# A change to a kernel

A Trainium2 kernel in raw Bass. Each change is traced through the code before it is run; then its result is given, and at the end why.

## The inputs

From the reference program:

~~~python
kernel_name = 'mk_conv_seq_d2_conv_nchw192_r2_a106ce'
~~~

The reference program's inputs, by name, type and shape:

~~~text
x: float32 [4, 96, 128, 128]
L0_conv_w1: float32 [24, 96]
L0_conv_gamma: float32 [24]
L0_conv_beta: float32 [24]
L0_conv_running_mean: float32 [24]
L0_conv_running_var: float32 [24]
L0_conv_w2: float32 [864, 24]
L0_conv_b2: float32 [864]
L0_conv_bias: float32 [96]
L1_conv_beta: float32 [96]
L1_conv_gamma: float32 [96, 96]
~~~

## The kernel

This version passes the check below.

~~~python
from contextlib import ExitStack
import numpy as np
import concourse.bass as bass
from concourse import mybir
F32 = mybir.dt.float32
BF16 = mybir.dt.bfloat16
ALU = mybir.AluOpType
ACT = mybir.ActivationFunctionType
AX = mybir.AxisListType
BN_EPS = 1e-5
OFFSET = 2.0 ** -18
PEDESTAL = OFFSET ** 2
BETA_BOUND = (1e-6 + PEDESTAL) ** 0.5
GAMMA_BOUND = PEDESTAL ** 0.5
def steps(text):
    return tuple((w.rstrip("0123456789"), int(w[len(w.rstrip("0123456789")):] or 0)) for w in text.split())
ACT_STEPS = tuple(map(steps, (
    "rsqrt0 square2 base rsqrt1 rsqrt2 ahead0 pool2 rsqrt3 ahead1 pool3",
    "rsqrt0 square2 base rsqrt1 rsqrt2 ahead0 pool4 rsqrt3 ahead1 pool5",
    "rsqrt0 square2 base rsqrt1 rsqrt2 hidden taps ahead0 rsqrt3 ahead1",
    "rsqrt0 square2 base rsqrt1 rsqrt2 ahead0 pool0 rsqrt3 ahead1 pool1")))
PE_STEPS = tuple(map(steps, (
    "den0 den1 den2 next den3 after",
    "den0 den1 den2 next den3 after",
    "den0 den1 den2 hidden next taps den3 after",
    "den0 den1 den2 next den3 after")))
SP_STEPS = tuple(map(steps, (
    "store0 move0 store1 move1 store2 move2 late5 store3",
    "store0 move0 store1 move1 load0 store2 move2 load1 store3",
    "store0 move0 store1 move1 load2 store2 move2 store3",
    "store0 move0 store1 move1 load3 store2 move2 load4 store3")))
POOL_STEPS = tuple(map(steps, (
    "scale0 square3 scale1 scale2 scale3",
    "scale0 square3 scale1 scale2 scale3",
    "scale0 square3 scale1 scale2 scale3",
    "scale0 square3 scale1 scale2 scale3")))
PACK = (("w1", 72), ("w2", 384), ("bias", 3), ("bn", 4), ("beta", 1), ("gamma", 96))
SLOTS = 3
QUARTERS = 4
UP_LEFT, UP, UP_RIGHT, LEFT = range(4)
TAPS = 4
TAP_AT = {UP_LEFT: (0, 0), UP: (0, 1), UP_RIGHT: (0, 2), LEFT: (1, 0)}
def conv_gdn(nc, x, par, biasrow, out):
    B, C, H, W = x.shape
    QR = H // QUARTERS
    CD = C // SLOTS
    P = C + CD
    ROWS, COLS = QR + 1, W + 1
    UR = 8
    UNITS = QR // UR
    N = UR * W
    BANK = 512
    G = P // TAPS
    BIAS_PARTS = 3
    CUT = QR // 2
    PIECES = [(h, s) for h in range(2) for s in range(SLOTS)]
    ACT_SLOT, PE_SLOTS = 1, (0, 2)
    CONVS = UNITS * SLOTS
    NORMS = UNITS * QUARTERS
    assert P == 128 and N % BANK == 0 and UNITS % 2 == 0
    ctx = ExitStack()
    with ctx:
        def sb(name, shape, dt=F32):
            return ctx.enter_context(nc.sbuf_tensor(name, shape, dt))
        def sem(name):
            return ctx.enter_context(nc.semaphore(name))
        ximg = sb("ximg", [P, 2, SLOTS, ROWS * COLS])
        y = sb("y", [P, 2, SLOTS, N])
        yd = sb("yd", [C, 2, N])
        sq = sb("sq", [C, QUARTERS, N])
        norm = sb("norm", [C, QUARTERS, N])
        pool_out = sb("pool_out", [P, 2, (QR - CUT + 1) * COLS], BF16)
        part = sb("part", [P, len(PIECES)])
        taps = sb("taps", [P, 2 * SLOTS * TAPS])
        diag = sb("diag", [P, 2, SLOTS, P])
        ident = sb("ident", [P, P])
        hid = sb("hid", [P, TAPS])
        bnw = sb("bnw", [P, 5])
        beta_e = sb("beta_e", [C, 1])
        gam_e = sb("gam_e", [C, C])
        par_s = sb("par_s", [P, par.shape[1]])
        w1r = sb("w1r", [P, SLOTS, TAPS, G])
        bias_f = sb("bias_f", [BIAS_PARTS * 32, 2, SLOTS * P])
        bias_b = sb("bias_b", [BIAS_PARTS * 32, SLOTS * P], BF16)
        bias_p = sb("bias_p", [BIAS_PARTS * 32, SLOTS, P], BF16)
        ones = sb("ones", [BIAS_PARTS * 32, BANK], BF16)
        at = 0
        cols = {}
        for name, n in PACK:
            cols[name] = par_s[:, at:at + n]
            at += n
        w1_s = cols["w1"].rearrange("p (s r) -> p s r", s=SLOTS)
        w2_s = cols["w2"].rearrange("p (s m) -> p s m", s=SLOTS)
        bias_s, bnp, beta_s, gam_s = cols["bias"], cols["bn"], cols["beta"][0:C], cols["gamma"][0:C]
        R = w1_s.shape[2]
        warm = sb("warm", [P, 1])
        acc = ctx.enter_context(nc.psum_tensor("acc", [P, 2, N], F32))
        den = ctx.enter_context(nc.psum_tensor("den", [P, 2, N], F32))
        hid_ps = den[:, 1, 0:1]
        taps_ps = den[:, 1, BANK:BANK + SLOTS * TAPS]
        par_loaded = sem("par_loaded")
        x_loaded = [sem(f"x_loaded{i}") for i in range(len(PIECES))]
        pads_zeroed = sem("pads_zeroed")
        ones_set = sem("ones_set")
        setup = sem("setup")
        setup_own = sem("setup_own")
        bn_root = sem("bn_root")
        consts_ready = sem("consts_ready")
        pooled_act = sem("pooled_act")
        pooled_dve = sem("pooled_dve")
        hid_summed = sem("hid_summed")
        hid_ready = sem("hid_ready")
        taps_summed = sem("taps_summed")
        taps_ready = sem("taps_ready")
        diag_ready = sem("diag_ready")
        ident_ready = sem("ident_ready")
        ident_zeroed = sem("ident_zeroed")
        bias_zeroed = sem("bias_zeroed")
        bias_loaded = sem("bias_loaded")
        bias_split = sem("bias_split")
        based_act = sem("based_act")
        based_pe = sem("based_pe")
        tap_added = sem("tap_added")
        convolved = sem("convolved")
        d_moved = [sem(f"d_moved{i}") for i in range(2)]
        squared = sem("squared")
        squared_d = sem("squared_d")
        summed = sem("summed")
        normed = sem("normed")
        warmed = sem("warmed")
        scaled = sem("scaled")
        stored = [sem(f"stored{g}") for g in range(QUARTERS)]
        def conv_no(b, u, s):
            return b * CONVS + (u * SLOTS + s)
        def norm_no(b, u, g):
            return b * NORMS + (u * QUARTERS + g)
        def unit_no(b, u):
            return b * UNITS + u
        def act_bases(b, u):
            return unit_no(b, u) + 1
        def pe_bases(b, u, s):
            return unit_no(b, u) * len(PE_SLOTS) + PE_SLOTS.index(s) + 1
        def above_zero(n):
            return not isinstance(n, int) or n > 0
        def img(b):
            if isinstance(b, int):
                return ximg[:, b % 2]
            return ximg[:, bass.ds(b % 2, 1)].rearrange("p o s n -> p (o s) n")
        def img_rows(b, s):
            return img(b)[:, s, :].rearrange("p (r c) -> p r c", c=COLS)
        def tap_in(b, u, s, tap):
            r, c = TAP_AT[tap]
            at = (r + u * UR) * COLS + c
            return img(b)[:, s, at:at + UR * COLS].rearrange("p (r c) -> p r c", c=COLS)[:, :, 0:W]
        def tap_w(b, s, tap):
            at = s * TAPS + tap
            if isinstance(b, int):
                at += (b % 2) * SLOTS * TAPS
                return taps[:, at:at + 1]
            return taps[:, bass.ds((b % 2) * (SLOTS * TAPS) + at, 1)]
        def piece_rows(h):
            return (0, CUT) if h == 0 else (CUT, ROWS)
        def in_rows(ap):
            return ap.rearrange("p (r c) -> p r c", c=W)
        def quarter(u, g):
            return y[0:C, u % 2, g] if g < SLOTS else yd[:, u % 2]
        def out_rows(b, u, g):
            r = g * QR + u * UR
            if isinstance(b, int):
                return out[b, :, r:r + UR, :].rearrange("c r w -> c (r w)")
            return out[bass.ds(b, 1), :, r:r + UR, :].rearrange("o c r w -> (o c) (r w)")
        def load_piece(sp, b, i):
            h, s = PIECES[i]
            r0, r1 = piece_rows(h)
            src = x[b] if isinstance(b, int) else x[bass.ds(b, 1)].rearrange("o c h w -> (o c) h w")
            top = max(r0, 1) if s == 0 else r0
            a = s * QR - 1
            sp.dma_start(img_rows(b, s)[0:C, top:r1, 1:COLS], src[:, a + top:a + r1, :]).then_inc(x_loaded[i], 16)
            a = SLOTS * QR - 1
            sp.dma_start(img_rows(b, s)[C:P, r0:r1, 1:COLS],
                         src[s * CD:(s + 1) * CD, a + r0:a + r1, :]).then_inc(x_loaded[i], 16)
        def move_d(sp, b, u, s):
            sp.wait_ge(convolved, conv_no(b, u, s) + 1)
            sp.dma_start(yd[s * CD:(s + 1) * CD, u % 2], y[C:P, u % 2, s]).then_inc(d_moved[u % 2], 16)
        def store(sp, b, u, g):
            sp.wait_ge(scaled, norm_no(b, u, g) + 1)
            sp.dma_start(out_rows(b, u, g), norm[:, g]).then_inc(stored[g], 16)
        def load_next(sp, b, i):
            h, s = PIECES[i]
            sp.wait_ge(convolved, conv_no(b, 2 * h + 1, s) + 1)
            sp.wait_ge(x_loaded[i], 32 * (b + 2))
            load_piece(sp, b + 2, i)
        def sp_unit(sp, b, u):
            nb, nu = (b, u + 1) if u < UNITS - 1 else (b + 1, 0)
            for what, g in SP_STEPS[u]:
                if what == "store":
                    store(sp, b, u, g)
                elif what == "move" and nb < B:
                    move_d(sp, nb, nu, g)
                elif what in ("load", "late"):
                    lb = b - 1 if what == "late" else b
                    if 0 <= lb < B - 2:
                        load_next(sp, lb, g)
        def pool_on_act(act, b, i, k):
            h, s = PIECES[i]
            r0, r1 = piece_rows(h)
            r0 = max(r0, 1)
            act.wait_ge(x_loaded[i], 32 * (b + 1))
            src = img(b)[:, s, r0 * COLS:r1 * COLS]
            n = k if isinstance(b, int) and b == 0 else (b - 1) * len(PIECES) + ACT_POOLS + k
            if above_zero(n - 1):
                act.wait_ge(pooled_act, n - 1)
            nc.scalar.activation(pool_out[:, k % 2, 0:(r1 - r0) * COLS], src, ACT.Copy,
                                 accum_out=part[:, i:i + 1]).then_inc(pooled_act, 1)
        def hidden(act, b):
            act.wait_ge(hid_summed, b + 1)
            for t in range(TAPS):
                rows = slice(t * G, (t + 1) * G)
                ins = nc.scalar.activation(hid[rows, t:t + 1], hid_ps[rows], ACT.Relu, bias=bnw[rows, 1:2], scale=bnw[rows, 0:1])
            ins.then_inc(hid_ready, 1)
        def read_taps(act, b):
            act.wait_ge(taps_summed, b + 1)
            if isinstance(b, int):
                dst = taps[:, (b % 2) * SLOTS * TAPS:(b % 2 + 1) * SLOTS * TAPS]
            else:
                dst = taps[:, bass.ds((b % 2) * (SLOTS * TAPS), SLOTS * TAPS)]
            nc.scalar.copy(dst, taps_ps).then_inc(taps_ready, 1)
            act.wait_ge(taps_ready, b + 1)
            for s in PE_SLOTS:
                dst = diag[:, b % 2, s] if isinstance(b, int) else diag[:, bass.ds(b % 2, 1), s].rearrange("p o m -> p (o m)")
                nc.scalar.activation(dst, ident[:, :], ACT.Copy, scale=tap_w(b, s, UP)).then_inc(diag_ready, 1)
        def base(act, b, u, s):
            n = conv_no(b, u, s)
            if above_zero(n - 1):
                act.wait_ge(tap_added, 2 * n - 2)
            nc.scalar.activation(in_rows(acc[:, n_parity(u, s)]), tap_in(b, u, s, UP), ACT.Identity,
                                 bias=bias_s[:, s:s + 1], scale=tap_w(b, s, UP)).then_inc(based_act, 1)
        def n_parity(u, s):
            return (u * SLOTS + s) % 2
        def square(act, b, u, g):
            if above_zero(unit_no(b, u)):
                act.wait_ge(summed, norm_no(b, u, g) - QUARTERS + 1)
            act.wait_ge(convolved, conv_no(b, u, g) + 1)
            nc.scalar.activation(sq[:, g], quarter(u, g), ACT.Square).then_inc(squared, 1)
        def d_count(b, u):
            return (b * (UNITS // 2) + (u // 2 + 1)) * (16 * SLOTS)
        def rsqrt(act, b, u, g):
            act.wait_ge(summed, norm_no(b, u, g) + 1)
            if above_zero(unit_no(b, u)):
                act.wait_ge(stored[g], unit_no(b, u) * 16)
            nc.scalar.activation(norm[:, g], den[0:C, g % 2], ACT.Abs_reciprocal_sqrt,
                                 bias=beta_e[:, 0:1]).then_inc(normed, 1)
        def act_unit(act, b, u, last, pools):
            nb, nu = (b, u + 1) if u < UNITS - 1 else (b + 1, 0)
            conv = not (last and u == UNITS - 1)
            for what, g in ACT_STEPS[u]:
                if what == "ahead" and conv:
                    square(act, nb, nu, g)
                elif what == "square":
                    square(act, b, u, g)
                elif what == "rsqrt":
                    rsqrt(act, b, u, g)
                elif what == "base" and conv:
                    base(act, nb, nu, ACT_SLOT)
                elif what == "pool" and pools:
                    pool_on_act(act, b + 2 if u == UNITS - 1 else b + 1, g, g)
                elif last:
                    continue
                elif what == "hidden":
                    hidden(act, b + 1)
                elif what == "taps":
                    read_taps(act, b + 1)
        def hidden_sums(pe, b):
            if b == 0:
                pe.wait_ge(pooled_dve, DVE_POOLS)
                pe.wait_ge(pooled_act, ACT_POOLS)
            else:
                pe.wait_ge(pooled_act, ACT_POOLS + b * len(PIECES))
                pe.wait_ge(normed, norm_no(b - 1, TAPS_UNIT, 1) + 1)
            for i, (h, s) in enumerate(PIECES):
                ins = nc.tensor.matmul(hid_ps, w1r[:, s].rearrange("p t g -> p (t g)"), part[:, i:i + 1],
                                       start=i == 0, stop=i == len(PIECES) - 1)
            ins.then_inc(hid_summed, 1)
        def tap_sums(pe, b):
            pe.wait_ge(hid_ready, b + 1)
            for s in range(SLOTS):
                at = BANK + s * TAPS
                ins = nc.tensor.matmul(den[:, 1, at:at + TAPS], w2_s[:, s], hid[:, :], start=True, stop=True)
            ins.then_inc(taps_summed, 1)
        def base_on_pe(pe, b, u, s):
            n = conv_no(b, u, s)
            pe.wait_ge(diag_ready, b * len(PE_SLOTS) + PE_SLOTS.index(s) + 1)
            if above_zero(n - 1):
                pe.wait_ge(tap_added, 2 * n - 2)
            rows = BANK // W
            src = tap_in(b, u, s, UP)
            for j in range(N // BANK):
                dst = acc[:, n_parity(u, s), j * BANK:(j + 1) * BANK]
                nc.tensor.matmul(dst, diag[:, b % 2, s], src[:, j * rows:(j + 1) * rows], start=True, stop=False)
                ins = nc.tensor.matmul(dst, bias_p[:, s], ones[:, :], start=False, stop=True)
            ins.then_inc(based_pe, 1)
        def denominators(pe, b, u, g, last=False):
            n = norm_no(b, u, g)
            if g < SLOTS:
                pe.wait_ge(squared, unit_no(b, u) * SLOTS + g + 1)
            else:
                pe.wait_ge(squared_d, unit_no(b, u) + 1)
            if above_zero(n - 1):
                pe.wait_ge(normed, n - 1)
            if not last and (u, g) == (TAPS_UNIT, 3):
                pe.wait_ge(taps_ready, b + 2)
            if n == 1:
                pe.wait_ge(taps_ready, 1)
            for j in range(0, N, BANK):
                ins = nc.tensor.matmul(den[0:C, g % 2, j:j + BANK], gam_e[:, :], sq[:, g, j:j + BANK], start=True, stop=True)
            ins.then_inc(summed, 1)
        def pe_unit(pe, b, u, last):
            nb, nu = (b, u + 1) if u < UNITS - 1 else (b + 1, 0)
            fb, fu = (nb, nu + 1) if nu < UNITS - 1 else (nb + 1, 0)
            for what, g in PE_STEPS[u]:
                if what == "den":
                    denominators(pe, b, u, g, last)
                elif what == "hidden" and not last:
                    hidden_sums(pe, b + 1)
                elif what == "taps" and not last:
                    tap_sums(pe, b + 1)
                elif what == "next" and nb < B:
                    base_on_pe(pe, nb, nu, PE_SLOTS[1])
                elif what == "after" and fb < B:
                    base_on_pe(pe, fb, fu, PE_SLOTS[0])
        def n_scaled(b, u, s):
            return norm_no(b, u, s) - 2 * QUARTERS + 1
        def sums(b, u, s):
            return in_rows(acc[:, n_parity(u, s)])
        def blocks_y(u, s):
            return in_rows(y[:, u % 2, s])
        def tap_up_left(dve, b, u, s):
            if s == ACT_SLOT:
                dve.wait_ge(based_act, act_bases(b, u))
            else:
                dve.wait_ge(based_pe, pe_bases(b, u, s))
            if (u, s) == (0, 0):
                dve.wait_ge(taps_ready, b + 1)
            nc.vector.scalar_tensor_tensor(out=sums(b, u, s), in0=tap_in(b, u, s, UP_LEFT), scalar=tap_w(b, s, UP_LEFT),
                                           in1=sums(b, u, s), op0=ALU.mult, op1=ALU.add).then_inc(tap_added, 1)
        def tap_up_right(dve, b, u, s):
            dve.wait_ge(tap_added, 2 * conv_no(b, u, s) + 1)
            if unit_no(b, u) >= 2:
                dve.wait_ge(scaled, n_scaled(b, u, s))
                dve.wait_ge(d_moved[u % 2], d_count(b, u) - 16 * SLOTS)
            nc.vector.scalar_tensor_tensor(out=blocks_y(u, s), in0=tap_in(b, u, s, UP_RIGHT), scalar=tap_w(b, s, UP_RIGHT),
                                           in1=sums(b, u, s), op0=ALU.mult, op1=ALU.add).then_inc(tap_added, 1)
        def tap_left(dve, b, u, s):
            dve.wait_ge(tap_added, 2 * conv_no(b, u, s) + 2)
            nc.vector.scalar_tensor_tensor(out=blocks_y(u, s), in0=tap_in(b, u, s, LEFT), scalar=tap_w(b, s, LEFT),
                                           in1=blocks_y(u, s), op0=ALU.mult, op1=ALU.add).then_inc(convolved, 1)
        def square_d(pool, b, u):
            pool.wait_ge(d_moved[u % 2], d_count(b, u))
            nc.gpsimd.tensor_tensor(sq[:, SLOTS], quarter(u, SLOTS), quarter(u, SLOTS), ALU.mult).then_inc(squared_d, 1)
        def scale(pool, b, u, g):
            pool.wait_ge(normed, norm_no(b, u, g) + 1)
            nc.gpsimd.tensor_tensor(norm[:, g], quarter(u, g), norm[:, g], ALU.mult).then_inc(scaled, 1)
        TAPS_UNIT = UNITS - 2
        POOL_ON_ACT = (0, 2, 4, 5)
        POOL_ON_DVE = (1, 3)
        ACT_POOLS, DVE_POOLS = len(POOL_ON_ACT), len(POOL_ON_DVE)
        block = ctx.enter_context(nc.Block())
        @block.sync
        def _(sp):
            sp.wait_ge(pads_zeroed, 1)
            for i in range(len(PIECES)):
                load_piece(sp, 0, i)
            for i in range(len(PIECES)):
                sp.wait_ge(x_loaded[i], 32)
                load_piece(sp, 1, i)
            for s in range(SLOTS):
                move_d(sp, 0, 0, s)
            for b in range(B):
                for u in range(UNITS):
                    sp_unit(sp, b, u)
            for g in range(QUARTERS):
                sp.wait_ge(stored[g], 16 * UNITS * B)
        @block.scalar
        def _(act):
            act.dma_start(par_s[:, :], par[:, :]).then_inc(par_loaded, 16)
            act.wait_ge(bias_zeroed, 1)
            for i in range(BIAS_PARTS):
                act.dma_start(bias_f[32 * i:32 * i + 1, 0], biasrow[:, :]).then_inc(bias_loaded, 16)
            act.wait_ge(ones_set, 1)
            nc.scalar.activation(warm[:, :], warm[:, :], ACT.Abs_reciprocal_sqrt).then_inc(warmed, 1)
            act.wait_ge(setup, 1)
            nc.scalar.activation(bnw[:, 3:4], bnw[:, 2:3], ACT.Abs_reciprocal_sqrt).then_inc(bn_root, 1)
            for k, i in enumerate(POOL_ON_ACT):
                pool_on_act(act, 0, i, k)
            act.wait_ge(consts_ready, 1)
            hidden(act, 0)
            act.wait_ge(ident_ready, 1)
            read_taps(act, 0)
            base(act, 0, 0, ACT_SLOT)
            pool_on_act(act, 1, 0, 0)
            pool_on_act(act, 1, 1, 1)
            square(act, 0, 0, 0)
            square(act, 0, 0, 1)
            for u in range(UNITS - 1):
                act_unit(act, 0, u, False, True)
            with act.Fori(1, B - 1) as b:
                act_unit(act, b - 1, UNITS - 1, False, True)
                for u in range(UNITS - 1):
                    act_unit(act, b, u, False, True)
            act_unit(act, B - 2, UNITS - 1, False, False)
            for u in range(UNITS):
                act_unit(act, B - 1, u, True, False)
        @block.tensor
        def _(pe):
            pe.wait_ge(consts_ready, 1)
            hidden_sums(pe, 0)
            tap_sums(pe, 0)
            pe.wait_ge(bias_split, 1)
            base_on_pe(pe, 0, 0, PE_SLOTS[0])
            base_on_pe(pe, 0, 0, PE_SLOTS[1])
            base_on_pe(pe, 0, 1, PE_SLOTS[0])
            for b in range(B):
                for u in range(UNITS):
                    pe_unit(pe, b, u, b == B - 1)
        @block.vector
        def _(dve):
            nc.vector.memset(warm[:, :], 1.0).then_inc(ones_set, 1)
            nc.vector.memset(hid[:, :], 0.0)
            nc.vector.memset(w1r[:, :], 0.0)
            nc.vector.memset(ones[:, :], 1.0)
            nc.vector.memset(bias_f[:, :], 0.0).then_inc(bias_zeroed, 1)
            dve.wait_ge(par_loaded, 16)
            nc.vector.tensor_scalar(bnw[:, 2:3], bnp[:, 3:4], BN_EPS, None, ALU.add).then_inc(setup, 1)
            step = [0]
            def chained(ins):
                step[0] += 1
                ins.then_inc(setup_own, 1)
                dve.wait_ge(setup_own, step[0])
            chained(nc.vector.tensor_scalar(gam_s, gam_s, GAMMA_BOUND, None, ALU.max))
            chained(nc.vector.tensor_tensor(gam_e[:, :], gam_s, gam_s, ALU.mult))
            chained(nc.vector.tensor_scalar(gam_e[:, :], gam_e[:, :], PEDESTAL, None, ALU.subtract))
            chained(nc.vector.tensor_scalar(beta_s, beta_s, BETA_BOUND, None, ALU.max))
            chained(nc.vector.tensor_tensor(beta_e[:, :], beta_s, beta_s, ALU.mult))
            chained(nc.vector.tensor_scalar(beta_e[:, :], beta_e[:, :], PEDESTAL, None, ALU.subtract))
            for t in range(TAPS):
                chained(nc.vector.tensor_copy(w1r[:, :, t, 0:R], w1_s))
            dve.wait_ge(bn_root, 1)
            v, r, q = bnw[:, 2:3], bnw[:, 3:4], bnw[:, 4:5]
            for _ in range(2):
                chained(nc.vector.tensor_tensor(q, r, r, ALU.mult))
                chained(nc.vector.tensor_tensor(q, q, v, ALU.mult))
                chained(nc.vector.tensor_scalar(q, q, -0.5, 1.5, ALU.mult, ALU.add))
                chained(nc.vector.tensor_tensor(r, r, q, ALU.mult))
            chained(nc.vector.tensor_tensor(r, r, bnp[:, 0:1], ALU.mult))
            chained(nc.vector.tensor_tensor(q, r, bnp[:, 2:3], ALU.mult))
            chained(nc.vector.tensor_tensor(bnw[:, 1:2], bnp[:, 1:2], q, ALU.subtract))
            nc.vector.tensor_scalar(bnw[:, 0:1], r, 1.0 / (H * W), None, ALU.mult).then_inc(consts_ready, 1)
            dve.wait_ge(bias_loaded, 16 * BIAS_PARTS)
            b_at, rest, part_b = bias_f[:, 0], bias_f[:, 1], bias_b[:, :]
            for i in range(BIAS_PARTS):
                chained(nc.vector.tensor_copy(part_b, b_at))
                row = slice(32 * i, 32 * i + 32)
                chained(nc.vector.tensor_copy(bias_p[row].rearrange("p s m -> p (s m)"), bias_b[row]))
                chained(nc.vector.tensor_tensor(rest, b_at, part_b, ALU.subtract))
                chained(nc.vector.tensor_copy(b_at, rest))
            nc.vector.tensor_copy(rest[:, 0:1], b_at[:, 0:1]).then_inc(bias_split, 1)
            for j in POOL_ON_DVE:
                h, s = PIECES[j]
                r0, r1 = piece_rows(h)
                r0 = max(r0, 1)
                dve.wait_ge(x_loaded[j], 32)
                nc.vector.reduce_sum(part[:, j:j + 1], img(0)[:, s, r0 * COLS:r1 * COLS], AX.X).then_inc(pooled_dve, 1)
            blocks = [(b, u, s) for b in range(B) for u in range(UNITS) for s in range(SLOTS)]
            for n, block_n in enumerate(blocks):
                tap_up_left(dve, *block_n)
                if n:
                    tap_left(dve, *blocks[n - 1])
                tap_up_right(dve, *block_n)
            tap_left(dve, *blocks[-1])
        @block.gpsimd
        def _(pool):
            nc.gpsimd.memset(ximg[:, :, :, :].rearrange("p b s (r c) -> p (b s r) c", c=COLS)[:, :, 0:1], 0.0)
            nc.gpsimd.memset(ximg[0:C, :, 0, 1:COLS], 0.0).then_inc(pads_zeroed, 1)
            nc.gpsimd.memset(ident[:, :], 0.0).then_inc(ident_zeroed, 1)
            pool.wait_ge(ident_zeroed, 1)
            nc.gpsimd.affine_select(out=ident[:, :], in_=ident[:, :], compare_op=ALU.not_equal, fill=1.0, base=0,
                                    pattern=[[-1, P]], channel_multiplier=1).then_inc(ident_ready, 1)
            with pool.Fori(0, B) as b:
                for u in range(UNITS):
                    for what, g in POOL_STEPS[u]:
                        if what == "scale":
                            scale(pool, b, u, g)
                        else:
                            square_d(pool, b, u)
_OUT = (4, 96, 128, 128)
def kernel(x, L0_conv_w1, L0_conv_gamma, L0_conv_beta, L0_conv_running_mean, L0_conv_running_var, L0_conv_w2,
           L0_conv_b2, L0_conv_bias, L1_conv_beta, L1_conv_gamma):
    import concourse.bacc as bacc
    from concourse.bass_utils import run_bass_kernel_spmd
    w1t, w2, gammat = np.asarray(L0_conv_w1).T, np.asarray(L0_conv_w2), np.asarray(L1_conv_gamma).T
    C, R = w1t.shape
    CD, G, taps = C // SLOTS, 128 // TAPS, w2.reshape(C, -1, R)
    def by_slots(a):
        return np.stack([np.concatenate([a, a[s * CD:(s + 1) * CD]]) for s in range(SLOTS)], 1)
    w2_rows = np.zeros((TAPS, G, C), np.float32)
    w2_rows[:, :R] = taps[:, :TAPS].transpose(1, 2, 0)
    w2_rows[:, R] = np.asarray(L0_conv_b2).reshape(C, -1)[:, :TAPS].T
    bn = np.zeros((TAPS, G, 4), np.float32)
    for i, a in enumerate((L0_conv_gamma, L0_conv_beta, L0_conv_running_mean, L0_conv_running_var)):
        bn[:, :R, i] = np.asarray(a)
    bn[:, R, 1] = 1.0
    bias = by_slots(np.asarray(L0_conv_bias).reshape(-1, 1))
    fields = {
        "w1": by_slots(w1t).reshape(128, -1),
        "w2": by_slots(w2_rows.reshape(128, C).T).transpose(2, 1, 0).reshape(128, -1),
        "bias": bias.reshape(128, SLOTS),
        "bn": bn.reshape(128, 4),
        "beta": np.pad(np.asarray(L1_conv_beta).reshape(-1, 1), ((0, CD), (0, 0))),
        "gamma": np.pad(gammat, ((0, CD), (0, 0))),
    }
    arrays = {
        "x": np.ascontiguousarray(x),
        "par": np.ascontiguousarray(np.concatenate([fields[name] for name, _ in PACK], 1)),
        "biasrow": np.ascontiguousarray(bias.reshape(128, SLOTS).T.reshape(1, -1)),
    }
    nc = bacc.Bacc("TRN2", target_bir_lowering=False, num_devices=1)
    aps = {n: nc.dram_tensor(f"in_{n}", a.shape, F32, kind="ExternalInput").ap() for n, a in arrays.items()}
    out = nc.dram_tensor("out_y", _OUT, F32, kind="ExternalOutput").ap()
    conv_gdn(nc, out=out, **aps)
    r = run_bass_kernel_spmd(nc, [{f"in_{n}": a for n, a in arrays.items()}], core_ids=[0])
    return r.results[0]["out_y"]
~~~

## The check

Each version is built for the chip and then run in the instruction-level simulator with its race detector on. The run must end, and the outputs must be finite and agree with the reference within bounds. A version can fail by a data race, a semaphore race, a deadlock, NaN or inf, wrong values, a read of memory that it has not written, or a refusal by the build. The simulator fills memory that was never written with NaN and refuses most reads of bytes that still belong to an earlier tile. The race detector takes semaphore waits and drains, with what follows from them, as order. Queue order serves between TensorE's matmuls and transposes, except in the row-tile case below; on another engine it does not order a compute instruction's write after an earlier compute instruction's read, whatever the distance. It also counts as data races, when nothing orders them, two engines on one PSUM bank and 32-partition quadrant, reads included; two matmuls from different row tiles of one tiling mode into one bank and quadrant; and two Pool instructions in which different Q7 cores both read or both write the same 16 partitions, the cores being counted from each operand's start partition. A wait on an engine's compute instruction covers its earlier compute instructions. Most reads of SBUF or PSUM bytes last written under another tensor's name are refused, padding included.

## Change 1, to the kernel above

~~~diff
--- before.py
+++ after.py
@@ -70,12 +70,13 @@
         sq = sb("sq", [C, QUARTERS, N])
         norm = sb("norm", [C, QUARTERS, N])
         pool_out = sb("pool_out", [P, 2, (QR - CUT + 1) * COLS], BF16)
-        part = sb("part", [P, len(PIECES)])
+        part = sb("part", [P, len(PIECES) + 1])
         taps = sb("taps", [P, 2 * SLOTS * TAPS])
         diag = sb("diag", [P, 2, SLOTS, P])
         ident = sb("ident", [P, P])
         hid = sb("hid", [P, TAPS])
-        bnw = sb("bnw", [P, 5])
+        bnw = sb("bnw", [P, 6])
+        own_tap = sb("own_tap", [P, TAPS])
         beta_e = sb("beta_e", [C, 1])
         gam_e = sb("gam_e", [C, C])
         par_s = sb("par_s", [P, par.shape[1]])
@@ -109,7 +110,10 @@
         pooled_act = sem("pooled_act")
         pooled_dve = sem("pooled_dve")
         hid_summed = sem("hid_summed")
+        hid_normed = sem("hid_normed")
         hid_ready = sem("hid_ready")
+        own_tap_set = sem("own_tap_set")
+        own_tap_zeroed = sem("own_tap_zeroed")
         taps_summed = sem("taps_summed")
         taps_ready = sem("taps_ready")
         diag_ready = sem("diag_ready")
@@ -137,9 +141,12 @@
         def unit_no(b, u):
             return b * UNITS + u
         def act_bases(b, u):
-            return unit_no(b, u) + 1
+            return unit_no(b, u) + 2
         def pe_bases(b, u, s):
-            return unit_no(b, u) * len(PE_SLOTS) + PE_SLOTS.index(s) + 1
+            return unit_no(b, u) * len(PE_SLOTS) + PE_SLOTS.index(s)
+        def diagonals(b, s):
+            place = PE_SLOTS.index(s) if b else len(PE_SLOTS) - 1 - PE_SLOTS.index(s)
+            return b * len(PE_SLOTS) + place + 1
         def above_zero(n):
             return not isinstance(n, int) or n > 0
         def img(b):
@@ -201,23 +208,38 @@
                     lb = b - 1 if what == "late" else b
                     if 0 <= lb < B - 2:
                         load_next(sp, lb, g)
+        def first_rows(i, part_of):
+            r0, r1 = piece_rows(PIECES[i][0])
+            r0, mid = max(r0, 1), (r0 + r1) // 2
+            return {"all": (r0, r1), "top": (r0, mid), "end": (mid, r1)}[part_of]
+        def first_pool(engine, i, part_of):
+            r0, r1 = first_rows(i, part_of)
+            engine.wait_ge(x_loaded[i], 32)
+            src = img(0)[:, PIECES[i][1], r0 * COLS:r1 * COLS]
+            col = len(PIECES) if part_of == "end" else i
+            if engine is nc.vector:
+                nc.vector.reduce_sum(part[:, col:col + 1], src, AX.X).then_inc(pooled_dve, 1)
+            else:
+                k = [p[0] for p in POOL_ON_ACT].index(i)
+                if k > 1:
+                    engine.wait_ge(pooled_act, k - 1)
+                nc.scalar.activation(pool_out[:, k % 2, 0:(r1 - r0) * COLS], src, ACT.Copy,
+                                     accum_out=part[:, col:col + 1]).then_inc(pooled_act, 1)
         def pool_on_act(act, b, i, k):
             h, s = PIECES[i]
             r0, r1 = piece_rows(h)
             r0 = max(r0, 1)
             act.wait_ge(x_loaded[i], 32 * (b + 1))
             src = img(b)[:, s, r0 * COLS:r1 * COLS]
-            n = k if isinstance(b, int) and b == 0 else (b - 1) * len(PIECES) + ACT_POOLS + k
-            if above_zero(n - 1):
-                act.wait_ge(pooled_act, n - 1)
+            n = (b - 1) * len(PIECES) + ACT_POOLS + k
+            act.wait_ge(pooled_act, n - 1)
             nc.scalar.activation(pool_out[:, k % 2, 0:(r1 - r0) * COLS], src, ACT.Copy,
                                  accum_out=part[:, i:i + 1]).then_inc(pooled_act, 1)
         def hidden(act, b):
             act.wait_ge(hid_summed, b + 1)
-            for t in range(TAPS):
-                rows = slice(t * G, (t + 1) * G)
-                ins = nc.scalar.activation(hid[rows, t:t + 1], hid_ps[rows], ACT.Relu, bias=bnw[rows, 1:2], scale=bnw[rows, 0:1])
-            ins.then_inc(hid_ready, 1)
+            nc.scalar.activation(bnw[:, 5:6], hid_ps, ACT.Identity, bias=bnw[:, 1:2], scale=bnw[:, 0:1]).then_inc(hid_normed, 1)
+            act.wait_ge(hid_normed, b + 1)
+            nc.scalar.activation(hid[:, :], own_tap[:, :], ACT.Relu, scale=bnw[:, 5:6]).then_inc(hid_ready, 1)
         def read_taps(act, b):
             act.wait_ge(taps_summed, b + 1)
             if isinstance(b, int):
@@ -226,9 +248,9 @@
                 dst = taps[:, bass.ds((b % 2) * (SLOTS * TAPS), SLOTS * TAPS)]
             nc.scalar.copy(dst, taps_ps).then_inc(taps_ready, 1)
             act.wait_ge(taps_ready, b + 1)
-            for s in PE_SLOTS:
-                dst = diag[:, b % 2, s] if isinstance(b, int) else diag[:, bass.ds(b % 2, 1), s].rearrange("p o m -> p (o m)")
-                nc.scalar.activation(dst, ident[:, :], ACT.Copy, scale=tap_w(b, s, UP)).then_inc(diag_ready, 1)
+        def diagonal(act, b, s):
+            dst = diag[:, b % 2, s] if isinstance(b, int) else diag[:, bass.ds(b % 2, 1), s].rearrange("p o m -> p (o m)")
+            nc.scalar.activation(dst, ident[:, :], ACT.Copy, scale=tap_w(b, s, UP)).then_inc(diag_ready, 1)
         def base(act, b, u, s):
             n = conv_no(b, u, s)
             if above_zero(n - 1):
@@ -270,16 +292,23 @@
                     hidden(act, b + 1)
                 elif what == "taps":
                     read_taps(act, b + 1)
+                    for s in PE_SLOTS:
+                        diagonal(act, b + 1, s)
         def hidden_sums(pe, b):
             if b == 0:
-                pe.wait_ge(pooled_dve, DVE_POOLS)
-                pe.wait_ge(pooled_act, ACT_POOLS)
+                order = [(0, pooled_act, 1), (2, pooled_act, 2), (1, pooled_dve, 1), (4, pooled_act, 3),
+                         (3, pooled_dve, 2), (5, pooled_act, 4), (len(PIECES), pooled_dve, 3)]
             else:
-                pe.wait_ge(pooled_act, ACT_POOLS + b * len(PIECES))
+                order = [(i, pooled_act, ACT_POOLS + b * len(PIECES)) for i in range(len(PIECES))]
                 pe.wait_ge(normed, norm_no(b - 1, TAPS_UNIT, 1) + 1)
-            for i, (h, s) in enumerate(PIECES):
-                ins = nc.tensor.matmul(hid_ps, w1r[:, s].rearrange("p t g -> p (t g)"), part[:, i:i + 1],
-                                       start=i == 0, stop=i == len(PIECES) - 1)
+            for k, (i, pooled, n) in enumerate(order):
+                if b == 0 or k == 0:
+                    pe.wait_ge(pooled, n)
+                ins = nc.tensor.matmul(hid_ps, w1r[:, (i % len(PIECES) % SLOTS if i < len(PIECES) else SLOTS - 1)].rearrange("p t g -> p (t g)"), part[:, i:i + 1],
+                                       start=k == 0, stop=k == len(order) - 1)
+                if b == 0 and i == 1:
+                    for _ in range(WAKING):
+                        nc.tensor.matmul(den[0:P, 0, 0:BANK], bias_p[:, 0], ones[:, :], start=True, stop=True)
             ins.then_inc(hid_summed, 1)
         def tap_sums(pe, b):
             pe.wait_ge(hid_ready, b + 1)
@@ -289,7 +318,7 @@
             ins.then_inc(taps_summed, 1)
         def base_on_pe(pe, b, u, s):
             n = conv_no(b, u, s)
-            pe.wait_ge(diag_ready, b * len(PE_SLOTS) + PE_SLOTS.index(s) + 1)
+            pe.wait_ge(diag_ready, diagonals(b, s))
             if above_zero(n - 1):
                 pe.wait_ge(tap_added, 2 * n - 2)
             rows = BANK // W
@@ -335,7 +364,9 @@
         def blocks_y(u, s):
             return in_rows(y[:, u % 2, s])
         def tap_up_left(dve, b, u, s):
-            if s == ACT_SLOT:
+            if (b, u, s) == (0, 0, 0):
+                dve.wait_ge(based_act, 1)
+            elif s == ACT_SLOT:
                 dve.wait_ge(based_act, act_bases(b, u))
             else:
                 dve.wait_ge(based_pe, pe_bases(b, u, s))
@@ -360,9 +391,10 @@
         def scale(pool, b, u, g):
             pool.wait_ge(normed, norm_no(b, u, g) + 1)
             nc.gpsimd.tensor_tensor(norm[:, g], quarter(u, g), norm[:, g], ALU.mult).then_inc(scaled, 1)
+        WAKING = 14
         TAPS_UNIT = UNITS - 2
-        POOL_ON_ACT = (0, 2, 4, 5)
-        POOL_ON_DVE = (1, 3)
+        POOL_ON_ACT = ((0, "all"), (2, "all"), (4, "all"), (5, "top"))
+        POOL_ON_DVE = ((1, "all"), (3, "all"), (5, "end"))
         ACT_POOLS, DVE_POOLS = len(POOL_ON_ACT), len(POOL_ON_DVE)
         block = ctx.enter_context(nc.Block())
         @block.sync
@@ -390,13 +422,17 @@
             nc.scalar.activation(warm[:, :], warm[:, :], ACT.Abs_reciprocal_sqrt).then_inc(warmed, 1)
             act.wait_ge(setup, 1)
             nc.scalar.activation(bnw[:, 3:4], bnw[:, 2:3], ACT.Abs_reciprocal_sqrt).then_inc(bn_root, 1)
-            for k, i in enumerate(POOL_ON_ACT):
-                pool_on_act(act, 0, i, k)
+            for i, part_of in POOL_ON_ACT:
+                first_pool(act, i, part_of)
+            act.wait_ge(own_tap_set, 1)
             act.wait_ge(consts_ready, 1)
             hidden(act, 0)
             act.wait_ge(ident_ready, 1)
             read_taps(act, 0)
+            base(act, 0, 0, 0)
+            diagonal(act, 0, PE_SLOTS[1])
             base(act, 0, 0, ACT_SLOT)
+            diagonal(act, 0, PE_SLOTS[0])
             pool_on_act(act, 1, 0, 0)
             pool_on_act(act, 1, 1, 1)
             square(act, 0, 0, 0)
@@ -413,10 +449,9 @@
         @block.tensor
         def _(pe):
             pe.wait_ge(consts_ready, 1)
+            pe.wait_ge(bias_split, 1)
             hidden_sums(pe, 0)
             tap_sums(pe, 0)
-            pe.wait_ge(bias_split, 1)
-            base_on_pe(pe, 0, 0, PE_SLOTS[0])
             base_on_pe(pe, 0, 0, PE_SLOTS[1])
             base_on_pe(pe, 0, 1, PE_SLOTS[0])
             for b in range(B):
@@ -425,7 +460,6 @@
         @block.vector
         def _(dve):
             nc.vector.memset(warm[:, :], 1.0).then_inc(ones_set, 1)
-            nc.vector.memset(hid[:, :], 0.0)
             nc.vector.memset(w1r[:, :], 0.0)
             nc.vector.memset(ones[:, :], 1.0)
             nc.vector.memset(bias_f[:, :], 0.0).then_inc(bias_zeroed, 1)
@@ -464,12 +498,8 @@
                 chained(nc.vector.tensor_tensor(rest, b_at, part_b, ALU.subtract))
                 chained(nc.vector.tensor_copy(b_at, rest))
             nc.vector.tensor_copy(rest[:, 0:1], b_at[:, 0:1]).then_inc(bias_split, 1)
-            for j in POOL_ON_DVE:
-                h, s = PIECES[j]
-                r0, r1 = piece_rows(h)
-                r0 = max(r0, 1)
-                dve.wait_ge(x_loaded[j], 32)
-                nc.vector.reduce_sum(part[:, j:j + 1], img(0)[:, s, r0 * COLS:r1 * COLS], AX.X).then_inc(pooled_dve, 1)
+            for i, part_of in POOL_ON_DVE:
+                first_pool(dve, i, part_of)
             blocks = [(b, u, s) for b in range(B) for u in range(UNITS) for s in range(SLOTS)]
             for n, block_n in enumerate(blocks):
                 tap_up_left(dve, *block_n)
@@ -482,6 +512,11 @@
             nc.gpsimd.memset(ximg[:, :, :, :].rearrange("p b s (r c) -> p (b s r) c", c=COLS)[:, :, 0:1], 0.0)
             nc.gpsimd.memset(ximg[0:C, :, 0, 1:COLS], 0.0).then_inc(pads_zeroed, 1)
             nc.gpsimd.memset(ident[:, :], 0.0).then_inc(ident_zeroed, 1)
+            nc.gpsimd.memset(own_tap[:, :], 0.0).then_inc(own_tap_zeroed, 1)
+            pool.wait_ge(own_tap_zeroed, 1)
+            for t in range(TAPS):
+                ins = nc.gpsimd.memset(own_tap[t * G:(t + 1) * G, t:t + 1], 1.0)
+            ins.then_inc(own_tap_set, 1)
             pool.wait_ge(ident_zeroed, 1)
             nc.gpsimd.affine_select(out=ident[:, :], in_=ident[:, :], compare_op=ALU.not_equal, fill=1.0, base=0,
                                     pattern=[[-1, P]], channel_multiplier=1).then_inc(ident_ready, 1)
~~~

### Trace

1. The hunks, with B=4, C=96, P=128, G=32, UNITS=4, N=1024, CUT=16, ROWS=33, COLS=129.
- `part` grows to 7 columns, `bnw` to 6; new `own_tap` [128,4].
- New semaphores `hid_normed`, `own_tap_set`, `own_tap_zeroed`.
- `act_bases` becomes unit+2; `pe_bases` loses its +1; new `diagonals` for `diag_ready`.
- New `first_rows`, `first_pool` (`part`, `pool_out`, `pooled_act`, `pooled_dve`); `pool_on_act` serves b≥1 only.
- `hidden` becomes two activations through `bnw[:, 5:6]` and `own_tap`.
- `diagonal` is split off from `read_taps` and called in `act_unit`.
- `hidden_sums`: a wait per matmul for b=0, a seventh column, 14 extra matmuls into `den[0:P, 0, 0:BANK]`.
- `base_on_pe` waits on `diagonals(b, s)`; `tap_up_left` for (0,0,0) waits `based_act` 1.
- Piece 5 is split into "top" (ScalarE) and "end" (VectorE).
- ScalarE prologue: `base(act, 0, 0, 0)` and reordered diagonals. TensorE: `bias_split` wait moves up, first base removed.
- VectorE loses `memset(hid)`; GpSimd gains five memsets of `own_tap`.

2. Pooling of image 0. Piece 5 is (h=1, s=2), rows 16..33, mid=24: top is 16..24 into column 5, end is 24..33 into column 6. Together they cover the old rows once. The `w1r` index `i % 6 % 3` equals s for i<6, and i=6 takes slot 2, the slot of piece 5. ScalarE's k runs 0..3 for pieces 0, 2, 4, 5; k=2 waits `pooled_act` 1 before reusing `pool_out[:, 0]`, k=3 waits 2. ACT_POOLS stays 4, so `pool_on_act(act, 1, 0, 0)` has n=4 and waits 3, the last writer of buffer 0. For b≥1 only columns 0..5 are read, each a whole piece. The sum is unchanged.

3. Does each matmul of `order` wait for its own column? ScalarE counts: piece 0→1, 2→2, 4→3, 5→4. VectorE counts: piece 1→1, 3→2, column 6→3. All seven entries carry these numbers. Each semaphore has one incrementing engine. `then_inc(hid_summed, 1)` stays on the column 6 matmul, since the extra matmuls do not rebind `ins`.

4. Do the 14 extra matmuls with `start=True` break the open group in `hid_ps`? `den[:, 0]` is 1024 fp32, two banks; `den[:, 1, 0:1]` lies in the third bank of `den`, the extra matmuls fill the first. The Trainium skill, "PSUM — Partial Sum Buffer", states that a first matmul clears written-bits only in the bank holding its output. The group at `hid_ps` keeps its bits. The operands `bias_p` and `ones` are written on VectorE before `then_inc(bias_split, 1)`, which TensorE now awaits first; VectorE reaches that line without needing TensorE. The operand pair and the 512-column width are those of the bias matmul in `base_on_pe`. The next user of that bank is `denominators` with `start=True`, on TensorE's own queue with the same start partition 0; ScalarE reads it only after `summed`.

5. `hidden`. The first activation reads `hid_ps` after `hid_summed`, and writes `bnw[:, 5:6]`; the second waits `hid_normed` b+1. Relu(own_tap·v) gives relu(v) where the mask is 1 and 0 elsewhere, provided v is finite on all 128 rows. Padded rows have var 0, so v0=1e-5 and a finite root, times gamma 0; `w1r` pads are zero; row R gets bias 1.0. All of `hid` is written, so the removed memset, which carried no increment, is not missed. Reuse for image b+1: `read_taps(b)` waited `taps_summed`, which follows `hid_ready` b+1 and the reads of `hid`. That wait orders both rewrites.

6. Base counts. ScalarE increments `based_act`: (0,0,0)→1, (0,0,1)→2, unit k→k+2, matching `act_bases`; unit 15 gives 17. TensorE increments `based_pe`: (0,0,2)→1, (0,1,0)→2, (0,1,2)→3; `pe_bases` gives 0·2+1=1, 2, 3, and (3,3,2) gives 31 of 31 bases. `diag_ready` for b=0: slot 2→1, slot 0→2; `diagonals(0,2)`=1, `diagonals(0,0)`=2; b=1 gives 3 and 4 in `PE_SLOTS` order. `base(act,0,0,0)` writes `acc[:, 0]` after the `taps_ready` wait; TensorE's next write there, n=2, waits `tap_added` 2, after both VectorE uses. `acc[:, 1]` for n=1 is a different pair of banks; n=3 waits 4. ScalarE's two prologue bases wait on nothing from VectorE, so no cycle forms.

7. `own_tap` on GpSimd. The zero memset is closed by `pool.wait_ge(own_tap_zeroed, 1)`. Then the loop:
- t=0: `own_tap[0:32, 0:1]`; t=1: `[32:64, 1:2]`; t=2: `[64:96, 2:3]`; t=3: `[96:128, 3:4]`.
The check counts Q7 cores from each operand's start partition, so each of these four runs on cores 0 and 1: core 0 takes partitions 0-15, then 32-47, 64-79, 96-111. The four touch disjoint partitions, so no two of them share a 16-partition group.

8. Neighbours before the loop. The full-height memsets of `ximg`, `ident` and `own_tap` start at partition 0, core k on partitions 16k..16k+15. They would clash with t=1..3, where cores 0 and 1 write groups owned by cores 2-7, but the `own_tap_zeroed` wait is on the last of them and covers the earlier ones.

9. Neighbour after the loop. `affine_select(out=ident[:, :], ...)` writes all 128 partitions from start 0: core 2 writes 32-47, core 6 writes 96-111. The memset t=1 writes 32-47 with core 0, and t=3 writes 96-111 with core 0. Is there an order between them? The only wait in between is `pool.wait_ge(ident_zeroed, 1)`, incremented by `memset(ident)`, which precedes the loop and covers none of the four. `own_tap_set` is awaited only by ScalarE. The Trainium skill, "GPSIMD Engine Reference", warns that consecutive Pool instructions are no barrier between the cores. So two unordered Pool instructions have different cores writing the same 16 partitions, which is the case the check lists. The bytes differ (`own_tap`, `ident`), but the listed rule speaks of partitions, not bytes. In the passing code every Pool operand starts at partition 0, so this pairing is new.

10. Remaining places. ScalarE reads `own_tap` after `own_tap_set`, placed on the t=3 memset, which by the check's rule covers t=0..2. Later Pool work, `scale(pool,0,0,0)`, waits `normed`, which follows ScalarE's `own_tap_set` wait. Memset starts 32, 64, 96 with 32 partitions each sit on quadrant edges. SBUF growth is 24 bytes per partition before padding.

11. Weighing. Counts, PSUM banks and values close in steps 2 to 6. The one open item is step 9: memsets t=1..3 against the `affine_select`, unordered on every schedule and met in the set-up, before any output. The doubt is whether the rule needs overlapping bytes; if it did, the version would pass. As worded, it applies, so the forecast is a data race on GpSimd.

Verdict before the run: it fails with a data race (chance of passing: 30 in 100).

### Result

The version failed with a data race.

~~~text
RaceCondition: Serialization hazard (Pool instruction with Q7 core 0 writing SBUF partitions 32-47 then Pool instruction with Q7 core 2 writing SBUF partitions 32-47): the earlier instruction is Pool instruction #10 and engine Pool is only synchronized with Pool instructions through #8 when the current instruction issues; two Q7 cores both reading, or both writing, the same 16 SBUF partitions at the same time can corrupt data and hang the Pool engine (seen on trn2 hardware). Make the Pool engine wait for the earlier instruction's completion before it issues the current one.
Earlier instruction:
I-1940 :  PL Memset out=[dt.float32@own_tap_set+129:[[4, 32], [1, 1]]] mode=Const constant=1065353216 
Current instruction:
I-1944 :  PL TensorScalarAffineSelect out=[dt.float32@ident_set:[[128, 128], [1, 128]]] in=[R[Pool_val_1065353216_1945], dt.float32@ident_set:[[128, 128], [1, 128]]] base=0 pattern=[[-1, 128]] channel_multiplier=1 compare_op=AluOpType.not_equal fill_value=nan  update:S[ident_ready]++1
~~~

## Trying a fix

Step 9 found it: offset 129 = 32·4 + 1 is memset t=1, Pool #10 on Q7 core 0, against `affine_select` on core 2. Pool must await `own_tap_set` before it; the increment on t=3 covers t=0..2, closing 64-79 and 96-111 as well.

~~~diff
--- before.py
+++ after.py
@@ -518,4 +518,5 @@
                 ins = nc.gpsimd.memset(own_tap[t * G:(t + 1) * G, t:t + 1], 1.0)
             ins.then_inc(own_tap_set, 1)
+            pool.wait_ge(own_tap_set, 1)
             pool.wait_ge(ident_zeroed, 1)
             nc.gpsimd.affine_select(out=ident[:, :], in_=ident[:, :], compare_op=ALU.not_equal, fill=1.0, base=0,
~~~

The wait stands between all four memsets and `affine_select`, and later Pool operands start at partition 0 again. `own_tap_set` reaches 1 once and stays there, so ScalarE's wait is unaffected and Pool awaits only its own earlier work: no cycle. The remaining risk is a fault that the early stop hid, in the new base counts or in the 14 extra matmuls; steps 4 and 6 found those closed. Chance of passing: 89 in 100.

The patched version passed the check.

The run confirms that `pool.wait_ge(own_tap_set, 1)` closes the reported pair and that no second fault was hidden; the patched version was not run on a chip. It cures the fault: the wait is on real completion of the four memsets. It gives up only their overlap with `affine_select` on the Pool queue, and no part of the change. Another place would be the loop moved behind `affine_select`, with a wait on `ident_ready` before it.

## Why change 1 failed

The rule comes from the check and its message: two unordered Pool instructions may not have different Q7 cores both write, or both read, the same 16 partitions, the cores being counted from each operand's start partition, whatever the tensors.

In the original kernel the wait on `ident_zeroed` covered the instruction just before `affine_select`, and every Pool operand started at partition 0, so each core kept to its own partitions.

The message reports corruption and hangs on trn2. The Trainium skill, "GPSIMD Engine Reference", agrees that Pool instructions form no barrier between cores.

The trace in hindsight. Step 9 decided it, and the message reports one of its pairs.

The doubt in step 11, whether the rule needs overlapping bytes, is settled: `own_tap` and `ident` share none and the race was still reported. The core numbering of step 7 rested on the check's wording, and the message confirms it for t=1. The t=2 and t=3 pairings were not reported. The four memsets need no waits among themselves in this check: the patched version has none inside the loop and passed. The trace named no second fault; the patched version keeps the pooling split, the extra matmuls and the base counts of steps 2 to 6, which settles them for the simulator only.

To carry over. When a change adds a Pool compute instruction with an operand that starts at another partition than those of its neighbours, count the Q7 cores from each start. Where different cores of two Pool instructions both read or both write the same 16 partitions, even in different tensors, the Pool queue must wait, before it issues the later one, for something that follows the completion of the earlier one. A wait that only another engine makes, or one on the semaphore of an instruction before the earlier one, does not give that order.
